# A change to a kernel

A Trainium2 kernel in raw Bass. Each change is traced through the code before it is run; then its result is given, and at the end why.

## The inputs

The reference program's inputs, by name, type and shape:

~~~text
x: float32 [8, 1024, 128]
adj: int32 [1024, 1024]
L0_gnn_Wq: float32 [128, 128]
L0_gnn_bq: float32 [128]
L0_gnn_Wk: float32 [128, 128]
L0_gnn_bk: float32 [128]
L0_gnn_Wv: float32 [128, 128]
L0_gnn_bv: float32 [128]
L0_gnn_Wo: float32 [128, 128]
L0_gnn_bo: float32 [128]
L0_gnn_gamma: float32 [128]
L0_gnn_beta: float32 [128]
L1_gnn_W: float32 [4, 128, 32]
L1_gnn_a: float32 [4, 64]
L2_gnn_W: float32 [8, 128, 16]
L2_gnn_a_src: float32 [8, 16]
L2_gnn_a_dst: float32 [8, 16]
L2_gnn_beta_tilde: float32 []
L2_gnn_W_out: float32 [128, 128]
L3_gnn_W1: float32 [128, 128]
L3_gnn_W2: float32 [128, 128]
L3_gnn_W3: float32 [128, 128]
~~~

## The kernel

This version passes the check below. Parts that the changes do not touch are left out, as marked.

~~~python
from contextlib import ExitStack
import concourse.bass as bass
from concourse import mybir
F32 = mybir.dt.float32
F32R = mybir.dt.float32r
BF16 = mybir.dt.bfloat16
I32 = mybir.dt.int32
ALU = mybir.AluOpType
ACT = mybir.ActivationFunctionType
AX = mybir.AxisListType
RMAX = bass.bass_isa.ReduceOp.max
P = 128
B, N, F = 8, 1024, 128
T = N // P
HALF = 512
EPS = 1e-5
CLIP_LO, CLIP_HI = 4.5399929762484854e-05, 22026.465794806718
STEEP = 2.0 ** 60
NEG = -1.0e30
class Core:
    def __init__(self, nc, ctx):
        self.nc = nc
        self.ctx = ctx
        sb = self.sb
# ... lines 25 to 34 left out
        self.passed = self.sem("passed")
        self.norm_sems = [self.sem(name) for name in ("stats_done", "moments_done", "var_done", "rstd_done",
                                                      "scaled", "h_ready", "h_turned", "h_t_ready")]
    def sb(self, name, shape, dt, ctx=None):
        return (ctx or self.ctx).enter_context(self.nc.sbuf_tensor(name, shape, dt))
    def ps(self, name, shape, ctx):
        return ctx.enter_context(self.nc.psum_tensor(name, shape, F32))
    def sem(self, name):
        return self.ctx.enter_context(self.nc.semaphore(name))
class Norm:
    def __init__(self, c, layer, aux):
        self.c, self.aux, self.layer = c, aux, layer
        (self.stats_done, self.moments_done, self.var_done, self.rstd_done, self.scaled, self.h_ready,
         self.h_turned, self.h_t_ready) = c.norm_sems
    def upto(self, n):
        return n + B * self.layer + 1
# ... lines 51 to 67 left out
    def dve_scale(self, eng, n, par):
        c = self.c
        eng.wait_ge(self.rstd_done, self.upto(n))
        for t in range(T):
            ins = eng.tensor_scalar(c.h[:, par, t, :], c.x[:, n, t, :], c.moments[:, t, 0:1],
                                    c.rstd[:, t:t + 1], ALU.subtract, ALU.mult)
# ... lines 74 to 87 left out
def wait_apart(c, eng, sem, value):
    eng.wait_ge(sem, value)
# ... lines 90 to 102 left out
        ins = eng.matmul(out[:, t, :], h_t[:, t * P:(t + 1) * P], w, start=True, stop=True)
    return ins
def project_rows(eng, out, w, h_t):
    for i in range(2):
        ins = eng.matmul(out[:, i * HALF:(i + 1) * HALF], w, h_t[:, i * HALF:(i + 1) * HALF],
                         start=True, stop=True)
    return ins
def layer0(c, x_in, adj_t, w):
    nc = c.nc
    H, DH = 4, F // 4
    STEPS = 2 * T
    COPIES = 4
    STACK = 16 * COPIES * H
    SCALE = float(DH) ** -0.5
    with ExitStack() as ctx:
        sb = lambda name, shape, dt=F32: c.sb(name, shape, dt, ctx)
        bound = sb("bound", [P, T, N])
        chunk = sb("chunk", [P, T, HALF])
        adj_in = chunk[:, 0:4, :].bitcast(I32).rearrange("p (a b) n -> p a (b n)", a=2)
        pick = sb("pick", [P, T, 32])
        spread = sb("spread", [P, T, P])
        wq, wk, wv, wo = (sb(k, [P, F]) for k in ("wq", "wk", "wv", "wo"))
        bq, bk = sb("bq", [P, 1]), sb("bk", [P, 1])
        bv, bo, gamma, beta = (sb(k, [P, F]) for k in ("bv", "bo", "gamma", "beta"))
        split = sb("split", [P, 2, N], F32R)
        qs = [sb(f"qs{i}", [P, H, N], F32R) for i in range(2)]
        ks = [sb(f"ks{i}", [P, H, N], F32R) for i in range(2)]
        v = [sb(f"v{i}", [P, T, F]) for i in range(2)]
        e = sb("e", [P, 4, 2, HALF])
        inv_sum = sb("inv_sum", [P, HALF])
        ctx_sb = sb("ctx_sb", [P, 2, HALF])
        late = sb("late", [P, 4, F])
        u = c.h_t[:, 0:HALF].rearrange("p (t f) -> p t f", t=4)
        stats2, moments2 = sb("stats2", [P, 4, 6]), sb("moments2", [P, 4, 2])
        var2, rstd2 = sb("var2", [P, 4]), sb("rstd2", [P, 4])
        s_ps = c.ps("s_ps", [P, 2, 2, HALF], ctx)
        ctx_ps = c.ps("ctx_ps", [P, HALF], ctx)
# ... lines 140 to 146 stand in the diff
        q_projected, q_hi, q_split, q_stacked = (c.sem(f"q_{k}") for k in ("projected", "hi", "split", "stacked"))
        k_projected, k_hi, k_split, k_stacked = (c.sem(f"k_{k}") for k in ("projected", "hi", "split", "stacked"))
        v_projected, v_ready, h_biased = c.sem("v_projected"), c.sem("v_ready"), c.sem("h_biased")
        s_ready, exp_done, p_ready, pv_done = (c.sem(k) for k in ("s_ready", "exp_done", "p_ready", "pv_done"))
        summed, inverted, chunk_copied, inv_spread, chunk_weighed, added, late_biased = (
            c.sem(k) for k in ("summed", "inverted", "chunk_copied", "inv_spread", "chunk_weighed", "added",
                               "late_biased"))
        o_projected, u_ready = c.sem("o_projected"), c.sem("u_ready")
        stats2_done, moments2_done, var2_done, rstd2_done, u_scaled, x_updated = (
            c.sem(k) for k in ("stats2_done", "moments2_done", "var2_done", "rstd2_done", "u_scaled", "x_updated0"))
        block = ctx.enter_context(nc.Block())
        def weighed_at(i):
# ... lines 159 to 165 stand in the diff
                sp.dma_start(dst[:, :], w[name].partition_broadcast(P)).then_inc(loaded, 16)
            sp.dma_start(pick[:, :, :], w["pick"]).then_inc(loaded, 16)
            sp.dma_start(spread[:, :, :], w["spread"]).then_inc(loaded, 16)
            for t in range(T):
                if t >= 2:
# ... lines 171 to 177 stand in the diff
                    for h in range(H):
                        sp.dma_start(dst[par][copy * DH:(copy + 1) * DH, h, :].bitcast(F32),
                                     split[h * DH:(h + 1) * DH, parts[copy], :].bitcast(F32)).then_inc(stacked, 16)
            def prepare(n, par):
                wait_apart(c, sp, s_ready, 32 * n + 32)
                stack(n, par, qs, (0, 0, 1, 1), q_split, q_stacked)
                stack(n, par, ks, (0, 1, 0, 1), k_split, k_stacked)
            def stage(b, par, first, more):
                if more:
                    prepare(b + 1, 1 - par)
            walk(sp, prepare, stage)
        @block.gpsimd
        def _(pool):
# ... lines 191 to 194 left out
            pool.affine_select(out=c.ident[:, :], in_=c.ident[:, :], compare_op=ALU.not_equal, fill=1.0, base=0,
                               pattern=[[-1, P]], channel_multiplier=1).then_inc(consts, 1)
            pool.wait_ge(consts, 1)
            pool.wait_ge(loaded, 192)
            def bias(n, par):
# ... lines 200 to 207 left out
            def prepare(n, par):
                nm.pool_rstd(pool, n)
                bias(n, par)
            def rstd_out(b, half):
                pool.wait_ge(var2_done, 2 * b + half + 1)
                pool.tensor_tensor(rstd2[:, :], var2[:, :], c.mhalf[:, 0:4], ALU.pow).then_inc(rstd2_done, 1)
            def add(b, i):
                half, j = weighed_at(i)
                m = 2 * b + half - (0 if i >= 9 else 2)
                if j > 0:
                    pool.wait_ge(chunk_weighed, 8 * m + j + 9)
                    pool.wait_ge(added, 7 * m + j + 7)
                    acc = ctx_sb[:, half, :]
                    pool.tensor_tensor(acc, acc, chunk[:, j, :], ALU.add).then_inc(added, 1)
            def stage(b, par, first, more):
                for i in range(STEPS):
                    if not (first and i < 9):
                        add(b, i)
                    if more:
                        if i == 1:
                            nm.pool_rstd(pool, b + 1)
                        elif i == 8:
                            bias(b + 1, 1 - par)
# ... lines 231 to 242 left out
        def _(pe):
            pe.sem_inc(v_projected, 1)
            pe.sem_inc(s_ready, 64)
            pe.wait_ge(loaded, 192)
            pe.wait_ge(consts, 1)
            def turn(n, par):
                if not (isinstance(n, int) and n == 0):
# ... lines 250 to 258 left out
                pe.wait_ge(k_split, n + 1)
                project_nodes(pe, aux_t, c.h_t, wv[:, :]).then_inc(v_projected, 1)
            def prepare(n, par):
                turn(n, par)
# ... lines 263 to 276 stand in the diff
                if jt == 0:
                    pe.wait_ge(inverted, 2 * b + half + 1)
                for h in range(H):
                    ins = pe.matmul(sum_ps[h * DH:(h + 1) * DH, :], pick[:, jt, :], e[:, 2 * (i % 2) + h // 2, h % 2, :],
                                    start=(jt == 0), stop=(jt == T - 1), tile_position=(0, h * DH))
                ins.then_inc(summed, 1)
            def spread_inverses(b, i):
                half, j = weighed_at(i)
                pe.wait_ge(inverted, 2 * b + half + (2 if i >= 9 else 0))
# ... lines 286 to 294 left out
            def output(b, half):
                m = 2 * b + half
                pe.wait_ge(added, 7 * m + 15)
                pe.wait_ge(u_ready, m + 2)
# ... lines 299 to 326 stand in the diff
                        if i == 5:
                            turn(n, 1 - par)
                        elif i == 7:
                            q(n)
                        elif i == 9:
                            k(n)
                        elif i == 11:
                            vv(n)
                    if i == 13:
                        if more:
# ... lines 337 to 339 left out
            def tail():
                sums(B - 1, STEPS - 1)
                pe.wait_ge(chunk_copied, 16 * B)
                spread_inverses(B, 0)
                values(B - 1, 1, STEPS - 1)
# ... lines 345 to 355 left out
        def _(act):
            act.sem_inc(exp_done, 2)
            act.sem_inc(chunk_copied, 1)
            act.sem_inc(k_stacked, STACK)
            act.wait_ge(loaded, 192)
            def h_t(n):
                act.wait_ge(v_projected, n + 1)
                if not (isinstance(n, int) and n == 0):
                    act.wait_ge(x_updated, 2 * n - 1)
                nm.act_h_t(act, n)
            def high(n, projected, bias, done, free, value):
                act.wait_ge(projected, n + 1)
                act.wait_ge(free, value)
                act.activation(split[:, 0, :], aux[:, :], ACT.Identity, bias=bias[:, 0:1]).then_inc(done, 1)
            def q(n):
                high(n, q_projected, bq, q_hi, k_stacked, STACK * (n + 1))
            def k(n):
                high(n, k_projected, bk, k_hi, q_stacked, STACK * (n + 1))
            def prepare(n, par):
                h_t(n)
                q(n)
                k(n)
            def exps(b, i, hp):
                act.wait_ge(s_ready, 32 * b + 2 * i + hp + 65)
                if hp == 0:
                    act.wait_ge(pv_done, 16 * b + i + 1)
                act.activation(e[:, 2 * (i % 2) + hp, :, :], s_ps[:, hp, :, :], ACT.Exp,
                               scale=SCALE).then_inc(exp_done, 1)
            def copy_chunk(b, i):
                act.wait_ge(pv_done, 16 * b + i + 3)
                act.wait_ge(added, 14 * b + 7 * (i // T) + i % T + 1)
                act.activation(chunk[:, i % T, :], ctx_ps[:, :], ACT.Copy).then_inc(chunk_copied, 1)
# ... lines 388 to 398 stand in the diff
                            h_t(n)
                        elif i == 8:
                            q(n)
                        elif i == 10:
                            k(n)
            def tail():
                copy_chunk(B - 1, STEPS - 2)
                copy_chunk(B - 1, STEPS - 1)
# ... lines 407 to 409 left out
        def _(dve):
            dve.sem_inc(u_ready, 2)
            dve.sem_inc(x_updated, 2)
            dve.sem_inc(inverted, 1)
# ... lines 414 to 427 stand in the diff
                                         in1=split[:, 0, :].bitcast(F32), op0=ALU.add,
                                         op1=ALU.subtract).then_inc(done, 1)
            def v_out(n, par):
                dve.wait_ge(v_projected, n + 2)
                for half in range(2):
                    sl = slice(4 * half, 4 * half + 4)
                    ins = dve.tensor_tensor(v[par][:, sl, :], aux_t[:, sl, :],
# ... lines 435 to 447 stand in the diff
                tile = e[:, 2 * (i % 2) + hp, :, :]
                lim = bound[:, jt, half * HALF:(half + 1) * HALF].unsqueeze(1).to_broadcast([P, 2, HALF])
                dve.scalar_tensor_tensor(out=tile, in0=tile, scalar=CLIP_LO, in1=lim, op0=ALU.max,
                                         op1=ALU.min).then_inc(p_ready, 1)
            def invert(b, half):
                dve.wait_ge(summed, 16 * b + 8 * half + 8)
                dve.reciprocal(inv_sum[:, :], sum_ps[:, :]).then_inc(inverted, 1)
            def weigh(b, i):
                half, j = weighed_at(i)
                m = 2 * b + half - (0 if i >= 9 else 2)
                dve.wait_ge(inv_spread, 8 * m + j + 1)
                values = chunk[:, j, :]
                dve.tensor_tensor(ctx_sb[:, half, :] if j == 0 else values, values, ctx_ps[:, :],
                                  ALU.mult).then_inc(chunk_weighed, 1)
            def residual(b, par, half):
                m = 2 * b + half
                dve.wait_ge(o_projected, m + 1)
                dve.wait_ge(late_biased if half else h_biased, b + 1)
                dve.tensor_tensor(u[:, :, :], aux_t[:, 0:4, :], late[:, :, :] if half else c.h[:, par, 0:4, :],
# ... lines 467 to 477 left out
            def update(b, half):
                m = 2 * b + half
                dve.wait_ge(rstd2_done, m + 1)
                for t in range(4):
                    ins = dve.scalar_tensor_tensor(out=u[:, t, :], in0=u[:, t, :], scalar=moments2[:, t, 0:1],
                                                   in1=gamma[:, :], op0=ALU.subtract, op1=ALU.mult)
                    xt = c.x[:, b, 4 * half + t, :]
# ... lines 485 to 487 left out
                for t in range(4):
                    xt = c.x[:, b, 4 * half + t, :]
                    ins = dve.scalar_tensor_tensor(out=xt, in0=u[:, t, :], scalar=rstd2[:, t:t + 1], in1=xt,
                                                   op0=ALU.mult, op1=ALU.add)
                ins.then_inc(x_updated, 1)
# ... lines 493 to 502 stand in the diff
                        invert(b - 1, 1)
                    clip(b, i, 1)
                    if not first:
                        if i == 3:
                            residual(b - 1, 1 - par, 0)
                        elif i == 5:
                            update(b - 1, 0)
                        elif i == 14:
                            residual(b - 1, 1 - par, 1)
                        elif i == 15:
                            update(b - 1, 1)
                    if more:
                        if i == 0:
                            nm.dve_stats(dve, n)
                        elif i == 1:
                            nm.dve_moments(dve, n)
                        elif i == 4:
# ... lines 520 to 523 left out
                        elif i == 8:
                            low(n, q_hi, bq, q_split)
                        elif i == 10:
                            low(n, k_hi, bk, k_split)
                        elif i == 12:
                            v_out(n, 1 - par)
            def tail():
                for i in range(9):
# ... lines 532 to 534 left out
                    elif i == 4:
# ... lines 536 to 540 left out
def additive_layer(c, layer, H, w):
# ... lines 542 to 546 left out
    OWN = 2
    SC = T - OWN
    RING = 4
    L = str(layer)
    with ExitStack() as ctx:
        sb = lambda name, shape, dt=F32: c.sb(name + L, shape, dt, ctx)
# ... lines 553 to 558 left out
        s_row = sb("s_row", [H, N])
# ... lines 560 to 569 left out
        s_all = sb("s_all", [P, 2, N])
        steep = sb("steep", [P, 4, N], BF16)
        g = [sb(f"g{i}_", [P, T, N], BF16) for i in range(2)]
        sums = [sb(f"sums{i}_", [P, H, T, 2, W1]) for i in range(2)]
# ... lines 574 to 578 left out
        acc = c.ps("acc" + L, [P, 4, HALF], ctx)
        post = c.ps("post" + L, [P, 2, HALF], ctx)
        aux = c.ps("aux" + L, [P, N], ctx)
        aux_t = aux[:, :].rearrange("p (t f) -> p t f", t=T)
        s_dram = c.nc.dram_tensor("s_rows" + L, (2, H, N), F32, kind="Internal").ap()
        if layer == 2:
            w_out = sb("w_out", [P, F])
            out_t = sb("out_t", [P, N])
            post_t = post[:, :, :].rearrange("p a (t f) -> p (a t) f", f=F)
        sem = lambda name: c.sem(name + L)
        nm = Norm(c, layer, aux)
        if layer == 1:
            adj_in = sb("adj_in", [P, 2, N], I32)
            adj_loaded, adj_used = [sem("adj_loaded_a"), sem("adj_loaded_b")], sem("adj_used")
        loaded, wa_mult, wa_ready = (sem(k) for k in ("loaded", "wa_mult", "wa_ready"))
        v_projected, wh_ready, sd_projected, sd_ready, row_projected, row_ready = (
            sem(k) for k in ("v_projected", "wh_ready", "sd_projected", "sd_ready", "row_projected", "row_ready"))
        row_stored, s_loaded = sem("row_stored"), [sem("s_loaded_a"), sem("s_loaded_b")]
        top_partial, top_ready, z_ready, z_parts, factors = (
            sem(k) for k in ("top_partial", "top_ready", "z_ready", "z_parts", "factors"))
        vals_ready, hi_ready, rest1, mid_ready, parts_ready = (
            sem(k) for k in ("vals_ready", "hi_ready", "rest1", "mid_ready", "parts_ready"))
        base_summed, base_ready = sem("base_summed"), sem("base_ready")
        steep_ready, g_ready, acc_summed, acc_read = (
            sem(k) for k in ("steep_ready", "g_ready", "acc_summed", "acc_read"))
        scaled_sums, downs, totals, inverted, out_ready = (
            sem(k) for k in ("scaled_sums", "downs", "totals", "inverted", "out_ready"))
        x_updated = sem("x_updated")
        if layer == 1:
            neg_ready, exp_ready, x_relu = (sem(k) for k in ("neg_ready", "exp_ready", "x_relu"))
        else:
            prior_steps, prior_ready, out_turned, out_t_ready, out_projected = (
                sem(k) for k in ("prior_steps", "prior_ready", "out_turned", "out_t_ready", "out_projected"))
        block = ctx.enter_context(nc.Block())
        def part(par, k):
# ... lines 614 to 620 left out
        def _(sp):
            sp.dma_start(wv[:, :], w["wv"]).then_inc(loaded, 16)
            for k in range(2):
                sp.dma_start(a_row[:, k, :], w["a"][k].partition_broadcast(P)).then_inc(loaded, 16)
            if layer == 2:
                sp.dma_start(w_out[:, :], w["w_out_t"]).then_inc(loaded, 16)
                sp.dma_start(pr[:, 0:1], w["beta_tilde"].partition_broadcast(P)).then_inc(loaded, 16)
            if layer == 1:
                for t in range(T):
                    if t >= 2:
                        sp.wait_ge(adj_used, t - 1)
                    sp.dma_start(adj_in[:, t % 2, :], w["adj_t"][t * P:(t + 1) * P, :]).then_inc(adj_loaded[t % 2], 16)
            sp.sem_inc(row_stored, 16)
            def prepare(n, par):
                sp.wait_ge(row_ready, n + 2)
                sp.dma_start(s_dram[par], s_row[:, :]).then_inc(row_stored, 16)
            def stage(b, par, first, more):
                sp.wait_ge(row_stored, 16 * b + 32)
                for h in range(H):
                    if more and H == 8 and h == H - 1:
                        prepare(b + 1, 1 - par)
                    sp.wait_ge(g_ready, T * (H * b + h) + T)
                    sp.dma_start(s_all[:, h % 2, :], s_dram[par, h, :].partition_broadcast(P)).then_inc(s_loaded[h % 2], 16)
                if more and H == 4:
                    prepare(b + 1, 1 - par)
            walk(sp, prepare, stage, lambda: None)
        @block.gpsimd
        def _(pool):
            def prepare_parts(n, par):
# ... lines 650 to 652 left out
                pool.tensor_tensor(all_vals(), all_vals(), part(par, 0), ALU.subtract).then_inc(rest1, 1)
                pool.wait_ge(mid_ready, n + 1)
                pool.tensor_tensor(part(par, 2), all_vals(), part(par, 1), ALU.subtract).then_inc(parts_ready, 1)
# ... lines 656 to 658 left out
            def combine(b, par):
                pool.wait_ge(acc_read, 4 * H * (b + 1) + 4)
                pool.wait_ge(base_ready, T * (b + 1))
                sm = sums[par]
                for h in range(H):
                    pool.tensor_tensor(sm[:, h, :, 0, :], sm[:, h, :, 0, :],
                                       up[par][:, :, h].unsqueeze(2).to_broadcast([P, T, W1]), ALU.mult)
# ... lines 666 to 668 left out
                for h in range(H):
                    ins = pool.tensor_tensor(sm[:, h, :, 1, :], sm[:, h, :, 1, :],
                                             down[par][:, :, h].unsqueeze(2).to_broadcast([P, T, W1]), ALU.mult)
# ... lines 672 to 675 left out
            def stage(b, par, first, more):
                if more:
# ... lines 678 to 680 left out
                if more:
# ... lines 682 to 684 left out
        def _(pe):
            pe.sem_inc(acc_summed, 8)
            pe.wait_ge(loaded, 16 * (5 if layer == 2 else 3))
# ... lines 688 to 700 left out
            def rows(n, par):
                pe.wait_ge(sd_ready, n + 1)
                for i in range(2):
                    ins = pe.matmul(aux[0:H, i * HALF:(i + 1) * HALF], wa[:, 0, :],
                                    c.h_t[:, i * HALF:(i + 1) * HALF], start=True, stop=True)
# ... lines 706 to 764 left out
        def _(act):
            act.sem_inc(row_ready, 1)
            if layer == 2:
# ... lines 768 to 770 left out
                act.activation(pr[:, 4:5], pr[:, 3:4], ACT.Ln, bias=c.ones[:, 0:1])
                act.activation(pr[:, 6:7], c.ones[:, 0:1], ACT.Ln, bias=pr[:, 5:6]).then_inc(prior_ready, 1)
            act.wait_ge(wa_ready, 1)
            def copy(out_ap, in_ap, done):
                act.activation(out_ap, in_ap, ACT.Copy).then_inc(done, 1)
# ... lines 776 to 784 left out
            def exps(n, par):
                act.wait_ge(z_parts, n + 1)
                act.activation(up[par][:, :, :], z_up[:, :, :], ACT.Exp)
                act.activation(down[par][:, :, :], z_down[:, :, :], ACT.Exp)
                act.activation(keyf[:, :, :, 0], dz[:, :, :], ACT.Exp, bias=prior[:, 0:1])
                act.activation(keyf[:, :, :, 1], dz[:, :, :], ACT.Exp, bias=prior[:, 0:1],
                               scale=0.2).then_inc(factors, 1)
            def hi(n, par):
                act.wait_ge(vals_ready, n + 1)
                copy(part(par, 0), all_vals(), hi_ready)
            def mid(n, par):
                act.wait_ge(rest1, n + 1)
                copy(part(par, 1), all_vals(), mid_ready)
            def prepare(n, par):
                for step in (h_t, wh_out, row_out, exps, hi, mid):
                    step(n, par)
            if H == 4:
                table = {2: [h_t], 4: [wh_out], 6: [row_out, exps], 7: [hi, mid]}
            else:
                table = {2: [h_t], 3: [wh_out], 5: [row_out, exps], 6: [hi], 7: [mid]}
            def compare(b, par, h, jt):
                x = T * (H * b + h) + 2 * T
                act.wait_ge(g_ready, x + OWN + jt - RING + 1 if jt >= RING else x - T + OWN + SC + jt - RING + 1)
                act.activation(steep[:, (SC * h + jt) % RING, :], s_all[:, h % 2, :], ACT.Relu,
                               bias=steep_d[par][:, jt, h:h + 1], scale=STEEP).then_inc(steep_ready, 1)
# ... lines 810 to 815 left out
            def stage(b, par, first, more):
                for h in range(H):
                    act.wait_ge(s_loaded[h % 2], 16 * (H // 2) * b + 16 * (h // 2) + 16)
                    for jt in range(SC):
                        compare(b, par, h, jt)
                        if more and H == 4 and jt == SC // 2 - 1:
                            pieces(table, 2 * h, b + 1, 1 - par)
                    if more:
                        pieces(table, 2 * h + 1 if H == 4 else h, b + 1, 1 - par)
                    if not first:
                        if layer == 1 and h == 3:
                            neg_exp(b - 1)
                        elif layer == 2 and h == 4:
                            out_t_copy(b - 1)
            walk(act, prepare, stage, lambda: neg_exp(B - 1) if layer == 1 else out_t_copy(B - 1))
        @block.vector
        def _(dve):
            dve.sem_inc(g_ready, 2 * T)
            dve.sem_inc(acc_read, 4)
            dve.wait_ge(loaded, 16 * (5 if layer == 2 else 3))
            if layer == 2:
                dve.tensor_scalar(pr[:, 1:2], pr[:, 0:1], -1.0, None, ALU.mult).then_inc(prior_steps, 1)
# ... lines 838 to 840 left out
                dve.wait_ge(prior_ready, 2)
                dve.scalar_tensor_tensor(out=pr[:, 7:8], in0=pr[:, 0:1], scalar=0.0, in1=pr[:, 4:5], op0=ALU.max,
                                         op1=ALU.add).then_inc(prior_steps, 1)
                dve.wait_ge(prior_steps, 3)
                dve.tensor_tensor(prior[:, :], pr[:, 7:8], pr[:, 6:7], ALU.mult)
            else:
                dve.memset(prior[:, :], 0.0)
            if layer == 1:
                for t in range(T):
                    dve.wait_ge(adj_loaded[t % 2], 16 * (t // 2 + 1))
                    dve.tensor_scalar(c.edge[:, t, :], adj_in[:, t % 2, :], 0, None, ALU.is_gt).then_inc(adj_used, 1)
                dve.wait_ge(adj_used, T)
            for k in range(2):
                ins = dve.tensor_tensor(wa_prod[:, k, :], wv[:, :], a_row[:, k, :], ALU.mult)
            ins.then_inc(wa_mult, 1)
            dve.wait_ge(wa_mult, 1)
            dve.tensor_reduce(wa[:, :, :], wa_prod[:, :, :].rearrange("p k (h d) -> p k h d", h=H), AX.X,
                              ALU.add).then_inc(wa_ready, 1)
            def stats(n, par):
# ... lines 860 to 870 left out
            def zs(n, par):
# ... lines 872 to 876 left out
                dve.tensor_scalar(z_up[:, :, :], z[:, :, :], 0.8, 0.0, ALU.mult, ALU.min)
                dve.tensor_scalar(z_down[:, :, :], z[:, :, :], -0.8, 0.0, ALU.mult, ALU.min)
                dve.tensor_scalar(steep_d[par][:, :, :], sd[:, :, 1, :], STEEP, None, ALU.mult)
                dve.tensor_scalar(minus_d[par][:, :, :], sd[:, :, 1, :], -1.0, None, ALU.mult).then_inc(z_parts, 1)
            def weigh(n, par):
# ... lines 882 to 885 left out
                for k in range(2):
                    dve.tensor_tensor(to[:, :, k, 0:DH], wh[:, :, :, :].rearrange("p t h d -> p (t h) d"),
                                      f[:, :, k:k + 1].to_broadcast([P, T * H, DH]), ALU.mult)
                dve.tensor_copy(to[:, :, :, DH], f).then_inc(vals_ready, 1)
            def prepare(n, par):
                for step in (stats, scale, sd_out, zs, weigh):
                    step(n, par)
            if H == 4:
                table = {0: [stats], 1: [scale], 5: [sd_out], 6: [zs], 7: [weigh]}
            else:
                table = {0: [stats], 1: [scale], 4: [sd_out], 5: [zs], 6: [weigh]}
            def read_sums(b, par, h, pair):
                dve.wait_ge(acc_summed, 4 * (H * b + h) + pair + 9)
                dve.tensor_reduce(sums[par][:, h, 2 * pair:2 * pair + 2, :, :].rearrange("p i k c -> p i (k c)"),
# ... lines 900 to 906 left out
            def post_a(b, par):
                dve.wait_ge(totals, b + 1)
                dve.reciprocal(inv[:, :, :], sums[par][:, :, :, 0, DH]).then_inc(inverted, 1)
                dve.wait_ge(inverted, b + 1)
                dve.tensor_tensor(out[:, :, :].rearrange("p t (h d) -> p h t d", h=H), sums[par][:, :, :, 0, 0:DH],
                                  inv[:, :, :].unsqueeze(3).to_broadcast([P, H, T, DH]), ALU.mult).then_inc(out_ready, 1)
                if layer == 1:
                    dve.wait_ge(out_ready, b + 1)
                    dve.tensor_scalar(neg[:, :, :], out[:, :, :], 0.0, None, ALU.min).then_inc(neg_ready, 1)
            def post_b(b):
                xb = c.x[:, b, :, :]
                if layer == 1:
# ... lines 919 to 928 left out
            def make_g(b, par, h, step):
                x = H * b + h
                if step < OWN:
                    jt = SC + step
# ... lines 933 to 935 left out
                    dve.scalar_tensor_tensor(out=g[h % 2][:, jt, :], in0=s_all[:, h % 2, :],
                                             scalar=minus_d[par][:, jt, h:h + 1], in1=c.edge[:, jt, :],
                                             op0=ALU.is_gt, op1=ALU.mult).then_inc(g_ready, 1)
                else:
                    jt = step - OWN
                    dve.wait_ge(steep_ready, SC * x + jt + 1)
                    dve.tensor_tensor(g[h % 2][:, jt, :], steep[:, (SC * h + jt) % RING, :], c.edge[:, jt, :],
                                      ALU.min).then_inc(g_ready, 1)
            def stage(b, par, first, more):
                for h in range(H):
                    for step in range(T):
                        make_g(b, par, h, step)
                        if step in (2, 4, 6, 7):
# ... lines 949 to 951 left out
                            elif not first:
# ... lines 953 to 955 left out
                        if more and H == 4 and step == 3:
                            pieces(table, 2 * h, b + 1, 1 - par)
                    if more:
                        pieces(table, 2 * h + 1 if H == 4 else h, b + 1, 1 - par)
                    if not first:
                        if h == 2:
                            post_a(b - 1, 1 - par)
                        elif h == (3 if H == 4 else 6):
# ... lines 964 to 970 left out
def layer3(c, x_out, adj, w):
    nc = c.nc
    KEEP = 4
    with ExitStack() as ctx:
        sb = lambda name, shape, dt=F32: c.sb(name, shape, dt, ctx)
        adj_in = sb("adj_in3", [P, 2, N], I32)
        bias = sb("bias3", [P, T, N], BF16)
# ... lines 978 to 986 left out
        s_ps = c.ps("s3_ps", [P, N], ctx)
# ... lines 988 to 991 left out
        sem = lambda name: c.sem(name + "3")
        nm = Norm(c, 3, aux)
        loaded, adj_loaded, adj_used = sem("weights"), [sem("adj_a"), sem("adj_b")], sem("adj_used")
        q_projected, q_ready, k_projected, k_ready, v_projected, v_ready = (
            sem(s) for s in ("q_projected", "q_ready", "k_projected", "k_ready", "v_projected", "v_ready"))
        s_ready, biased, minus_ready, shift_ready, leaky = (
            sem(s) for s in ("s_ready", "biased", "minus_ready", "shift_ready", "leaky"))
        exp_done, turned, zt_low, zt_high, o_ready = (
            sem(s) for s in ("exp_done", "turned", "zt_low", "zt_high", "o_ready"))
        inverted, res_ready, x_updated, stored = (sem(s) for s in ("inverted", "res_ready", "x_updated", "stored"))
        block = ctx.enter_context(nc.Block())
        @block.sync
        def _(sp):
            for dst, name in ((w1, "w1"), (w2, "w2"), (w3, "w3")):
                sp.dma_start(dst[:, :], w[name]).then_inc(loaded, 16)
            for t in range(T):
                if t >= 2:
                    sp.wait_ge(adj_used, t - 1)
                sp.dma_start(adj_in[:, t % 2, :], adj[t * P:(t + 1) * P, :]).then_inc(adj_loaded[t % 2], 16)
            def store(b):
                wait_apart(c, sp, x_updated, T * (b + 1))
                sp.dma_start(x_out[b].rearrange("(t p) f -> p t f", p=P), c.x[:, b, :, :]).then_inc(stored, 16)
# ... lines 1014 to 1017 left out
            sp.wait_ge(stored, 16 * B)
# ... lines 1019 to 1025 left out
        def _(pe):
            pe.wait_ge(loaded, 48)
# ... lines 1028 to 1044 left out
            def scores(m, par, i):
                if not (isinstance(m, int) and m == 0):
                    pe.wait_ge(biased, m)
                for j in range(2):
                    ins = pe.matmul(s_ps[:, j * HALF:(j + 1) * HALF], q[par][:, i * P:(i + 1) * P],
                                    k[par][:, j * HALF:(j + 1) * HALF], start=True, stop=True)
                ins.then_inc(s_ready, 1)
            def turn_weights(m, i):
                pe.wait_ge(exp_done, m + 1)
                if not (isinstance(m, int) and m == 0):
# ... lines 1055 to 1066 left out
            def step(b, par, i, first):
                m = T * b + i
                if i < T:
                    scores(m, par, i)
# ... lines 1071 to 1074 left out
            def stage(b, par, first, more):
# ... lines 1076 to 1078 left out
                for i in range(T):
                    step(b, par, i, first)
                    if more and i in table:
# ... lines 1082 to 1087 left out
        def _(act):
# ... lines 1089 to 1100 left out
            def exps(m, i):
                act.wait_ge(leaky, m + 1)
                act.wait_ge(shift_ready, m + 1)
                tile = z[:, i % 2, :]
                act.activation(tile, tile, ACT.Exp, bias=shift[:, i % 2:i % 2 + 1],
                               accum_out=total[:, i % KEEP:i % KEEP + 1]).then_inc(exp_done, 1)
# ... lines 1107 to 1109 left out
            def step(b, i, first):
                m = T * b + i
                if i < T:
                    exps(m, i)
                if not (first and i < 1):
                    low_half(m - 1)
            def stage(b, par, first, more):
                for i in range(T):
                    step(b, i, first)
                    if more and i in table:
                        table[i](b + 1, 1 - par)
            walk(act, prepare, stage, lambda: step(B - 1, T, False))
        @block.vector
        def _(dve):
            for t in range(T):
                dve.wait_ge(adj_loaded[t % 2], 16 * (t // 2 + 1))
                dve.tensor_scalar(bias[:, t, :], adj_in[:, t % 2, :], 0, NEG, ALU.is_le, ALU.mult).then_inc(adj_used, 1)
            dve.wait_ge(adj_used, T)
            def stats(n, par):
                nm.dve_stats(dve, n)
                nm.dve_moments(dve, n)
            def scale(n, par):
                nm.dve_scale(dve, n, par)
                nm.dve_relu(dve, n, par)
            def k_out(n, par):
                dve.wait_ge(k_projected, n + 1)
                dve.tensor_copy(k[par][:, :], aux[:, :]).then_inc(k_ready, 1)
            def prepare(n, par):
                for step in (stats, scale, k_out):
                    step(n, par)
            table = {0: stats, 1: scale, 4: k_out}
            def mask(m, i):
                a = i % 2
                wait_apart(c, dve, s_ready, m + 1)
                dve.tensor_tensor_reduce(z[:, a, :], s_ps[:, :], bias[:, i, :], 1.0, -3.0e38, ALU.add, ALU.max,
                                         top[:, a:a + 1]).then_inc(biased, 1)
                dve.wait_ge(biased, m + 1)
                dve.tensor_scalar(minus[:, a:a + 1], top[:, a:a + 1], -1.0, None, ALU.mult).then_inc(minus_ready, 1)
                dve.scalar_tensor_tensor(out=z[:, a, :], in0=z[:, a, :], scalar=0.2, in1=z[:, a, :], op0=ALU.mult,
                                         op1=ALU.max).then_inc(leaky, 1)
                dve.wait_ge(minus_ready, m + 1)
                dve.scalar_tensor_tensor(out=shift[:, a:a + 1], in0=top[:, a:a + 1], scalar=-0.2,
                                         in1=minus[:, a:a + 1], op0=ALU.mult, op1=ALU.min).then_inc(shift_ready, 1)
# ... lines 1153 to 1155 left out
            def output(m, b, i):
# ... lines 1157 to 1160 left out
                dve.tensor_scalar(res[:, :], o_ps[:, i % 2, 0:F], inv[:, a:a + 1], 0.0, ALU.mult,
# ... lines 1162 to 1173 left out
            def stage(b, par, first, more):
                for i in range(T):
                    if more and i in table and i < 4:
                        table[i](b + 1, 1 - par)
                    step(b, i, first)
                    if more and i == 4:
# ... lines 1180 to 1184 left out
def build(nc, a, out, layers=(0, 1, 2, 3)):
    with ExitStack() as ctx:
        c = Core(nc, ctx)
        if 0 in layers:
            layer0(c, a["x"], a["adj_t"], a)
        c.edge = c.sb("edge", [P, T, N], BF16)
        if 1 in layers:
            additive_layer(c, 1, 4, {"wv": a["w_1"], "a": (a["a_1"][0:F], a["a_1"][F:2 * F]),
                                     "adj_t": a["adj_t"]})
# ... lines 1194 to 1199 left out
        done = c.sem("out_stored")
        with nc.Block() as block:
            @block.sync
            def _(sp):
                for b in range(B):
                    sp.dma_start(out[b].rearrange("(t p) f -> p t f", p=P), c.x[:, b, :, :]).then_inc(done, 16)
                sp.wait_ge(done, 16 * B)
def layouts(x, adj, L0_gnn_Wq, L0_gnn_bq, L0_gnn_Wk, L0_gnn_bk, L0_gnn_Wv, L0_gnn_bv, L0_gnn_Wo, L0_gnn_bo,
# ... lines 1208 to 1211 left out
    return {
# ... lines 1213 to 1215 left out
        "x": x, "adj": adj, "adj_t": adj.T,
# ... lines 1217 to 1238 left out
~~~

## The check

Each version is built for the chip and then run in the instruction-level simulator with its race detector on. The run must end, and the outputs must be finite and agree with the reference within bounds. A version can fail by a data race, a semaphore race, a deadlock, NaN or inf, wrong values, a read of memory that it has not written, or a refusal by the build. The simulator fills memory that was never written with NaN and refuses most reads of bytes that still belong to an earlier tile.

## Change 1, to the kernel above

~~~diff
--- before.py
+++ after.py
@@ -140,7 +140,8 @@
         sum_ps = c.ps("sum_ps", [P, HALF], ctx)
         aux = c.ps("aux0", [P, N], ctx)
         aux_t = aux[:, :].rearrange("p (t f) -> p t f", t=T)
-        loaded, x_in_sem = c.sem("weights0_loaded"), c.sem("x_loaded")
+        loaded = c.sem("weights0_loaded")
+        x_loaded = [c.sem(f"x_loaded_{k}") for k in ("0", "1", "2_on")]
         adj_loaded, adj_used = [c.sem("adj_loaded_a"), c.sem("adj_loaded_b")], c.sem("adj_used")
         bounded, consts, ident0 = c.sem("bounded"), c.sem("consts"), c.sem("ident_zeroed")
         nm = Norm(c, 0, aux)
@@ -159,7 +160,9 @@
             return int(1 <= i <= 8), (i - 1) % T
         @block.sync
         def _(sp):
-            sp.dma_start(c.x[:, 0, :, :], x_in[0].rearrange("(t p) f -> p t f", p=P)).then_inc(x_in_sem, 16)
+            def load_x(b, done):
+                sp.dma_start(c.x[:, b, :, :], x_in[b].rearrange("(t p) f -> p t f", p=P)).then_inc(done, 16)
+            load_x(0, x_loaded[0])
             for dst, name in ((wq, "wq_t"), (wk, "wk_t"), (wv, "wv_t"), (wo, "wo_t"), (bq, "bq"), (bk, "bk")):
                 sp.dma_start(dst[:, :], w[name]).then_inc(loaded, 16)
             for dst, name in ((bv, "bv"), (bo, "bo"), (gamma, "gamma"), (beta, "beta")):
@@ -171,7 +174,7 @@
                     sp.wait_ge(adj_used, t - 1)
                 sp.dma_start(adj_in[:, t % 2, :], adj_t[t * P:(t + 1) * P, :]).then_inc(adj_loaded[t % 2], 16)
             for b in range(1, B):
-                sp.dma_start(c.x[:, b, :, :], x_in[b].rearrange("(t p) f -> p t f", p=P)).then_inc(x_in_sem, 16)
+                load_x(b, x_loaded[min(b, 2)])
             def stack(n, par, dst, parts, split_done, stacked):
                 sp.wait_ge(split_done, n + 1)
                 for copy in range(COPIES):
@@ -263,14 +266,13 @@
                 q(n)
                 k(n)
                 vv(n)
-            def scores(b, par, i):
+            def scores(b, par, i, hp):
                 half, jt = divmod(i, T)
-                for hp in range(2):
-                    pe.wait_ge(exp_done, 32 * b + 2 * i + hp + 1)
-                    for j in range(2):
-                        ins = pe.matmul(s_ps[:, hp, j, :], ks[par][:, 2 * hp + j, jt * P:(jt + 1) * P],
-                                        qs[par][:, 2 * hp + j, half * HALF:(half + 1) * HALF], start=True, stop=True)
-                    ins.then_inc(s_ready, 1)
+                pe.wait_ge(exp_done, 32 * b + 2 * i + hp + 1)
+                for j in range(2):
+                    ins = pe.matmul(s_ps[:, hp, j, :], ks[par][:, 2 * hp + j, jt * P:(jt + 1) * P],
+                                    qs[par][:, 2 * hp + j, half * HALF:(half + 1) * HALF], start=True, stop=True)
+                ins.then_inc(s_ready, 1)
             def sums(b, i):
                 half, jt = divmod(i, T)
                 pe.wait_ge(p_ready, 32 * b + 2 * i + 2)
@@ -299,28 +301,32 @@
                 for t in range(4):
                     ins = pe.matmul(aux_t[:, t, :], ctx_sb[:, half, t * P:(t + 1) * P], wo[:, :], start=True, stop=True)
                 ins.then_inc(o_projected, 1)
-            def first_scores(b, par):
-                pe.wait_ge(q_stacked, STACK * (b + 1))
-                pe.wait_ge(k_stacked, STACK * (b + 2))
-                scores(b, par, 0)
+            def stacks(n):
+                pe.wait_ge(q_stacked, STACK * (n + 1))
+                pe.wait_ge(k_stacked, STACK * (n + 2))
             def stage(b, par, first, more):
                 n = b + 1
                 if first:
-                    first_scores(b, par)
+                    stacks(b)
+                    for hp in range(2):
+                        scores(b, par, 0, hp)
                     pe.wait_ge(v_ready, b + 1)
                 for i in range(STEPS):
                     before = (b, par, i - 1) if i >= 1 else (b - 1, 1 - par, STEPS - 1)
-                    if not (first and i == 0):
-                        sums(before[0], before[2])
+                    after = (b, par, i + 1) if i + 1 < STEPS else (n, 1 - par, 0)
                     if not (first and i < 9):
                         pe.wait_ge(chunk_copied, 16 * b + i)
                         spread_inverses(b, i)
-                    if i + 1 < STEPS:
-                        scores(b, par, i + 1)
-                    elif more:
-                        first_scores(n, 1 - par)
+                    if not (first and i == 0):
+                        sums(before[0], before[2])
+                    if more or i + 1 < STEPS:
+                        if i + 1 == STEPS:
+                            stacks(n)
+                        scores(*after, 0)
                     if not (first and i == 0):
                         values(*before)
+                    if more or i + 1 < STEPS:
+                        scores(*after, 1)
                     if not first and i == 2:
                         output(b - 1, 0)
                     if more:
@@ -388,11 +394,11 @@
             def stage(b, par, first, more):
                 n = b + 1
                 for i in range(STEPS):
-                    exps(b, i, 0)
                     if i >= 2:
                         copy_chunk(b, i - 2)
                     elif not first:
                         copy_chunk(b - 1, i + STEPS - 2)
+                    exps(b, i, 0)
                     exps(b, i, 1)
                     if more:
                         if i == 6:
@@ -414,14 +420,14 @@
             dve.sem_inc(chunk_weighed, 8)
             dve.wait_ge(loaded, 192)
             dve.wait_ge(consts, 1)
-            for t in range(T):
-                dve.wait_ge(adj_loaded[t % 2], 16 * (t // 2 + 1))
-                a = adj_in[:, t % 2, :]
-                dve.tensor_scalar(bound[:, t, :], a, 0, CLIP_HI, ALU.not_equal, ALU.mult).then_inc(adj_used, 1)
-            dve.wait_ge(adj_used, T)
-            dve.tensor_scalar(bound[:, :, :], bound[:, :, :], CLIP_LO, None, ALU.max).then_inc(bounded, 1)
-            dve.wait_ge(bounded, 1)
-            dve.wait_ge(x_in_sem, 16 * B)
+            def bounds(tiles):
+                for t in tiles:
+                    dve.wait_ge(adj_loaded[t % 2], 16 * (t // 2 + 1))
+                    dve.tensor_scalar(bound[:, t, :], adj_in[:, t % 2, :], 0, CLIP_HI, ALU.not_equal,
+                                      ALU.mult).then_inc(adj_used, 1)
+                dve.wait_ge(adj_used, tiles[-1] + 1)
+                some = bound[:, tiles[0]:tiles[-1] + 1, :]
+                dve.tensor_scalar(some, some, CLIP_LO, None, ALU.max).then_inc(bounded, 1)
             def low(n, hi_done, bias, done):
                 dve.wait_ge(hi_done, n + 1)
                 dve.scalar_tensor_tensor(out=split[:, 1, :], in0=aux[:, :], scalar=bias[:, 0:1],
@@ -435,13 +441,17 @@
                                             bv[:, :].unsqueeze(1).to_broadcast([P, 4, F]), ALU.add)
                 ins.then_inc(v_ready, 1)
             def prepare(n, par):
+                dve.wait_ge(x_loaded[0], 16)
                 nm.dve_stats(dve, n)
                 nm.dve_moments(dve, n)
                 nm.dve_scale(dve, n, par)
                 nm.dve_relu(dve, n, par)
+                bounds(range(0, 2))
                 low(n, q_hi, bq, q_split)
                 low(n, k_hi, bk, k_split)
                 v_out(n, par)
+                bounds(range(2, T))
+                dve.wait_ge(bounded, 2)
             def clip(b, i, hp):
                 half, jt = divmod(i, T)
                 dve.wait_ge(exp_done, 32 * b + 2 * i + hp + 3)
@@ -493,10 +503,14 @@
                 dve.wait_ge(x_updated, m + 3)
             def stage(b, par, first, more):
                 n = b + 1
+                if first:
+                    dve.wait_ge(x_loaded[1], 16)
+                elif isinstance(b, int) and b == 1:
+                    dve.wait_ge(x_loaded[2], 16 * (B - 2))
                 for i in range(STEPS):
-                    clip(b, i, 0)
                     if not (first and i < 9):
                         weigh(b, i)
+                    clip(b, i, 0)
                     if i == 8:
                         invert(b, 0)
                     elif i == 0 and not first:
~~~

### Trace

Step 1. The hunks in order.
- Semaphores: `x_in_sem` is replaced by three, `x_loaded_0`, `x_loaded_1`, `x_loaded_2_on`.
- SP: `load_x(b, done)` loads `c.x[:, b]`. Batch 0 goes to the first semaphore, batch 1 to the second, batches 2 to 7 to the third.
- PE `scores` takes `hp` and handles one pair of `s_ps` banks per call.
- PE `stage`: `first_scores` becomes `stacks`; spreading now precedes `sums`, and the two halves of the next scores surround `values`.
- ACT: `copy_chunk` moves before `exps(b, i, 0)`.
- DVE preamble: the loop filling `bound` becomes `bounds(tiles)`, and the wait for all of x goes.
- DVE `prepare`: waits on x batch 0, then does the norm work, `bounds(range(0, 2))`, both `low` calls, `v_out`, `bounds(range(2, T))`.
- DVE `stage`: waits on `x_loaded[1]` and `x_loaded[2]`, and `weigh` moves before `clip(b, i, 0)`.

Step 2. The x semaphores. `x_loaded[min(b, 2)]` gives b=1 index 1, and b=2..7 index 2, so six DMAs add 6·16 = 96. The wait is `16 * (B - 2)` = 96, the full total, so a mixture of partial completions from several DMAs cannot meet it. The other two semaphores carry one DMA each and are waited on at 16, the full count that the Trainium skill's DMA page requires. The arithmetic is sound. Whether `isinstance(b, int) and b == 1` is ever true depends on `walk`, whose lines are left out; that stays undecided.

Step 3. The weights gate. The SP block issues batch 0 of x, six weights, four broadcasts, `pick` and `spread`: 12 DMAs on `loaded`, 12·16 = 192. PE, ACT, Pool and DVE wait for 192. All of these are issued before the first wait on SP, so the gate opens.

Step 4. The adjacency loop on SP, by hand. The lines are `if t >= 2:`, `sp.wait_ge(adj_used, t - 1)`, then the load into `adj_in[:, t % 2, :]`.
- t=0, 1: no wait.
- t=2: needs `adj_used` ≥ 1.
- t=3: needs 2.
- t=4: needs 3.
- t=7: needs 6.
After the loop SP issues x batches 1 to 7, and only then reaches `walk(sp, prepare, stage)`, which does the stacking. SP runs its stream in order, so no stacking DMA is issued until the t=7 wait has been met.

Step 5. Who raises `adj_used`? Only the `tensor_scalar` in `bounds`, one per tile. Before the change all eight were issued ahead of any other DVE work. Now `prepare` issues tiles 0 and 1 in `bounds(range(0, 2))`, which takes `adj_used` to 2. Its own wait, `dve.wait_ge(adj_used, tiles[-1] + 1)`, is 2 and is met. SP passes t=2 and t=3 and stops at t=4, where it needs 3. The third increment comes from `bounds(range(2, T))`, after both `low` calls and `v_out`. The question is whether DVE can get that far while SP stands at t=4.

Step 6. First `low` on DVE: `low(n, q_hi, bq, q_split)` with n=0 waits for `q_hi` ≥ 1. ACT raises that in `high(n, q_projected, bq, q_hi, k_stacked, STACK * (n + 1))`. `STACK` is 16·4·4 = 256, and ACT opens with `act.sem_inc(k_stacked, STACK)`, so the `free` wait is already met at 256. The other wait, `q_projected`, is raised by PE from the normalised h, which depends on x batch 0 and on the norm chain rather than on later SP work. So the q half can complete: `split[:, 0]` and `split[:, 1]` are written and `q_split` becomes 1.

Step 7. Second `low`: `low(n, k_hi, bk, k_split)` waits for `k_hi` ≥ 1. ACT raises it in `high(n, k_projected, bk, k_hi, q_stacked, STACK * (n + 1))`, so ACT must first see `q_stacked` ≥ 256. That guard exists because `split` is a single buffer that the q copies must leave before k overwrites it.

Is `q_stacked` seeded as `k_stacked` is? ACT's opening lines seed `exp_done`, `chunk_copied` and `k_stacked`. PE waits for `STACK * (n + 1)` on q and `STACK * (n + 2)` on k, so for batch 0 q expects 256 from real copies alone, while k expects 512 including its seed. The counts agree with no seed on q. Only `stack(n, par, qs, ...)` on SP then raises it: 4 copies × 4 heads × 16 = 256.

Step 8. The cycle.
- SP at t=4 waits for `adj_used` ≥ 3, and its stacking lies behind that wait.
- DVE has raised `adj_used` to 2 and waits in the second `low` for `k_hi` ≥ 1.
- ACT waits for `q_stacked` ≥ 256 before raising `k_hi`.
- `q_stacked` needs SP's first `stack`, which needs SP past t=4.
No other engine in the printed code raises any of these. Each wait is in one engine's in-order stream, so no timing avoids it. Nothing times out of a semaphore wait, and a faster DMA does not help, since the t=4 load is never issued.

Step 9. Could an earlier fault end the run first? On DVE before that point are its opening seeds and waits, the x batch 0 wait, the norm steps, two `not_equal` tiles, the first in-place `max` and the first `low`. The `max` reads `bound` tiles 0 and 1 after `adj_used` ≥ 2, so its read-after-write is ordered. Its operands are fp32 in SBUF, and the earlier version used the same instruction on all tiles. The aliasing of `adj_in` with `chunk` is harmless here, because `copy_chunk` first runs in stage 0, which is never reached. `dve.wait_ge(bounded, 2)` matches two increments, but comes later.

Step 10. The remaining edits, briefly. PE `scores(*after, 0)` unpacks `(b, par, i + 1)` plus `hp`, four arguments, as defined. Its wait `32 * b + 2 * i + hp + 1` keeps the old count, and the order of hp 0 then 1 is kept. With b and i+1=STEPS, `after` is `(n, 1 - par, 0)`, and `stacks(n)` precedes it. For ACT, `copy_chunk(b, i - 2)` now precedes `exps(b, i, 0)` and waits for `pv_done` ≥ 16b+i+1, the same value that `exps` waits for at step i, so this order adds no later demand on PE. None of these lines is reached at all, because ACT stops in its `prepare`.

Step 11. Weighing. The certain fault is the circular wait of SP, DVE and ACT in batch 0's preparation, met on every schedule. The undecided `b == 1` test could leave x batches 2 to 7 unguarded, but only later in the run, and it rests on unseen lines. The forecast is a deadlock: after two adjacency tiles SP waits for a third use, DVE waits for the k high part, and ACT waits for the q stacking.

Verdict before the run: it deadlocks (chance of passing: 3 in 100).

### Result

The version deadlocked.

~~~text
DeadlockException: Deadlock detected!
simulate(): machine quiescent with 50 timeline(s) still parked — deadlock:
  core 0 I-3297: parked on SemWait { wait: SyncWait { sync_type: semaphore, id: 122, ant_name: Some("q_stacked"), wait_mode: sem_ge_imm, wait_value: Some(256), wait_reg: None }, receive_overhead_ns: 8 }
  core 0 I-342: parked on SemWait { wait: SyncWait { sync_type: semaphore, id: 103, ant_name: Some("var_done"), wait_mode: sem_ge_imm, wait_value: Some(2), wait_reg: None }, receive_overhead_ns: 35 }
  core 0 I-4470: parked on SemWait { wait: SyncWait { sync_type: semaphore, id: 124, ant_name: Some("k_hi"), wait_mode: sem_ge_imm, wait_value: Some(1), wait_reg: None }, receive_overhead_ns: 7 }
[cut]
~~~

## Trying a fix

Step 8 found it: ACT's `q_stacked` ≥ 256 and DVE's `k_hi` ≥ 1 are two sides of its cycle. `bounds(range(2, T))` must precede the second `low`. Also mended: Step 2's undecided `b == 1` test, likely false if `walk` passes a register there.

~~~diff
--- before.py
+++ after.py
@@ -449,7 +449,7 @@
                 bounds(range(0, 2))
                 low(n, q_hi, bq, q_split)
+                bounds(range(2, T))
                 low(n, k_hi, bk, k_split)
                 v_out(n, par)
-                bounds(range(2, T))
                 dve.wait_ge(bounded, 2)
             def clip(b, i, hp):
@@ -506,7 +506,7 @@
                 if first:
                     dve.wait_ge(x_loaded[1], 16)
-                elif isinstance(b, int) and b == 1:
-                    dve.wait_ge(x_loaded[2], 16 * (B - 2))
                 for i in range(STEPS):
+                    if first and i == STEPS - 1:
+                        dve.wait_ge(x_loaded[2], 16 * (B - 2))
                     if not (first and i < 9):
                         weigh(b, i)
~~~

The remaining tiles wait only for their own loads, so `adj_used` passes 6, SP leaves its loop and stacks q, and ACT can raise `k_hi`. The moved wait still asks for 96, before batch 2 is read, whatever `walk` passes as b. The remaining risk is a count or race in the reordered stages, which the deadlock hid; their printed waits appear consistent, though several lines are left out. Chance of passing: 87 in 100.

The patched version passed the check.

The run confirms that the cycle is gone and that the reordered stages pass; the patched version was not run on a chip. It cures the deadlock, but gives up part of the deferral: six tiles now precede the second `low`. "must precede the second `low`" is too strong: SP's last wait is 6, so tiles 2 to 5 suffice there. The `b == 1` edit guessed at the left-out `walk`, and no run tested it alone.

## Why change 1 failed

The deciding rule, from the code, is that each wait sits ahead of its peer's increment in an in-order stream. In the passing kernel the eight uses stood before all other DVE work in the block, so SP was always released. A chip would hang too, since no timing avoids it (not run).

The trace in hindsight. Steps 4 to 8 decided it, and they hold. The message confirms the ACT and DVE waits of step 8; SP's is not in the printed part. Step 2 left the `isinstance(b, int) and b == 1` test open. The patched version no longer depends on it, but the run does not show whether the test was a fault. Step 10's reordering stands in the patched version, and this time the run reached it and passed.

To carry over. When a consumer that frees a small ring of load slots is moved later in its stream, check whether anything now ahead of it waits, directly or through other engines, on work that the loading queue issues only behind a wait for one of those moved uses.
